# A change to a kernel

A Trainium2 kernel in Tile. Each change is traced through the code before it is run; then its result is given, and at the end why.

## The inputs

From the reference program:

~~~python
kernel_name = 'mk_conv_preact_d4_conv_nhwc128_e787d1'
~~~

The reference program's inputs, by name, type and shape:

~~~text
x: float32 [2, 128, 128, 128]
L0_conv_Wq: float32 [128, 128]
L0_conv_bq: float32 [128]
L0_conv_Wk: float32 [128, 128]
L0_conv_bk: float32 [128]
L0_conv_Wv: float32 [128, 128]
L0_conv_bv: float32 [128]
L0_conv_Wp: float32 [128, 128]
L0_conv_bp: float32 [128]
L0_conv_bias_table: float32 [2209, 4]
L1_conv_w1: float32 [128, 128, 16, 2]
L1_conv_w2: float32 [128, 128, 16, 2]
L1_conv_ff_w0: float32 [128, 512]
L1_conv_ff_b0: float32 [512]
L1_conv_ff_w1: float32 [512, 128]
L1_conv_ff_b1: float32 [128]
L1_conv_ln_g: float32 [128]
L1_conv_ln_b: float32 [128]
L2_conv_Wf: float32 [128, 128]
L2_conv_bf: float32 [128]
L2_conv_Wi: float32 [128, 128]
L2_conv_bi: float32 [128]
L2_conv_Wd: float32 [128, 128]
L2_conv_bd: float32 [128]
L2_conv_A_real: float32 [64, 7, 7]
L2_conv_A_imag: float32 [64, 7, 7]
L2_conv_B_real: float32 [64, 7, 7]
L2_conv_B_imag: float32 [64, 7, 7]
L3_conv_W_in: float32 [512, 128]
L3_conv_conv_w: float32 [256, 1, 3, 3]
L3_conv_conv_b: float32 [256]
L3_conv_x_proj_w: float32 [4, 40, 256]
L3_conv_dt_proj_w: float32 [4, 256, 8]
L3_conv_dt_proj_b: float32 [4, 256]
L3_conv_A_logs: float32 [1024, 16]
L3_conv_Ds: float32 [1024]
L3_conv_ln_w: float32 [256]
L3_conv_ln_b: float32 [256]
L3_conv_W_out: float32 [128, 256]
~~~

## The kernel

This version passes the check below. Parts that the changes do not touch are left out, as marked.

~~~python
import math
from contextlib import ExitStack, contextmanager
import numpy as np
import concourse.bass as bass
import concourse.tile as tile
from concourse import mybir
F32 = mybir.dt.float32
AF = mybir.ActivationFunctionType
ALU = mybir.AluOpType
PSUM = bass.MemoryType.PSUM
DRAM = bass.MemoryType.DRAM
P = 128
NB = 2
C = 128
HW = 128
NTOK = HW * HW
def cols_of(handle, n, offset=0):
    return bass.AP(handle.tensor, handle.offset + offset, [[1, P], [P, n // P]])
def rows_of(handle, n, offset=0):
    return bass.AP(handle.tensor, handle.offset + offset, [[0, P], [1, n]])
class Consts:
    def __init__(self, ctx, tc, ins):
        nc = tc.nc
        pool = ctx.enter_context(tc.tile_pool(name="consts", bufs=1))
        self.ident = pool.tile([P, P], F32, name="ident")
        nc.sync.dma_start(self.ident, ins["c_ident"])
# ... lines 27 to 32 left out
def rsqrt_of(nc, out, in_, eps, mhalf):
    nc.gpsimd.tensor_scalar(out, in_, eps, None, ALU.add)
    nc.gpsimd.tensor_tensor(out, out, mhalf, ALU.pow)
def group_affine(tc, cs, small, psum, stats, scale, shift, tag, ps_tag="gn_ps"):
# ... lines 37 to 46 left out
    nc.vector.scalar_tensor_tensor(var, dev, dev, mv[:, 1:2], ALU.mult, ALU.add)
# ... lines 48 to 52 left out
    nc.vector.tensor_scalar(shift, mean, scale, -1.0, ALU.mult, ALU.mult)
def halves_affine(tc, cs, small, psum, stats, scale, shift, tag):
    nc = tc.nc
    n = stats.shape[1] // 2
# ... lines 57 to 59 left out
    nc.vector.tensor_tensor(low, cs.group[:, 0:half], cs.group[:, half:P], ALU.add)
    nc.vector.tensor_scalar(low, low, 0.5, None, ALU.mult)
# ... lines 62 to 79 left out
    nc.vector.tensor_tensor(dev, dev, dev, ALU.mult)
    nc.vector.tensor_tensor(dev, dev, mv[:, :, 1], ALU.add)
# ... lines 82 to 84 left out
    nc.vector.tensor_scalar(shift, mean, scale, -1.0, ALU.mult, ALU.mult)
# ... lines 86 to 96 left out
        prev = last.get(i.engine)
        if prev is not None:
            tc.add_manual_dep(
                i, prev.name,
                mybir.DependencyInfo(mybir.DependencyClass.NoSync, mybir.DependencyReason.DATA),
                reason="in_order",
            )
        last[i.engine] = i
def layer0(tc, cs, ins, x, x1, stats1):
    nc = tc.nc
# ... lines 107 to 112 stand in the diff
        w = pool("l0_w", 1)
        one = pool("l0_one", 1)
        two = pool("l0_two", 2)
        three = pool("l0_three", 3)
        ps_s = pool("l0_ps_s", 1, space=PSUM)
        ps_t = pool("l0_ps_t", 2, space=PSUM)
        ps_o = pool("l0_ps_o", 1, space=PSUM)
        ps_m = pool("l0_ps_m", 1, space=PSUM)
        wt = {}
        for k in ("q", "k", "v", "p"):
            wt[k] = w.tile([P, P], F32, name=f"w{k}T")
            nc.sync.dma_start(wt[k], ins[f"w{k}T"])
        bcol = {}
# ... lines 126 to 146 stand in the diff
        nc.sync.dma_start(bprow, rows_of(ins["L0_conv_bp"], P))
        rowps = ps_m.tile([P, 512], F32, name="rowps", tag="misc")
        nc.tensor.matmul(rowps[:, 0:P], bvx, wt["p"], start=True, stop=True)
        rowb = w.tile([P, P], F32, name="rowb")
        nc.vector.tensor_tensor(rowb, rowps[:, 0:P], bprow, ALU.add)
# ... lines 152 to 158 stand in the diff
            xl = two.tile([P, 8, C], F32, name=f"xl_{b}_{blk}", tag="xl")
            nc.sync.dma_start(xl, x[b, blk * 8 : blk * 8 + 8].rearrange("r w c -> w r c"))
            stats[b, blk] = xl
        def stats_group(b, blk, g, ps, tag):
            xl = stats[b, blk]
            tps = ps.tile([P, 4, P], F32, name=f"xt_{b}_{blk}_{g}", tag=tag)
            for j in range(4):
                nc.tensor.transpose(tps[:, j, :], xl[:, 4 * g + j, :], cs.ident)
            nc.vector.bn_stats(stats[b][:, blk * 2 + g, :], tps.rearrange("p a b -> p (a b)"))
        def normalise(b):
            sc = one.tile([P, 1], F32, name=f"sc0_{b}", tag=f"sc0_{b}")
            sh = one.tile([P, 1], F32, name=f"sh0_{b}", tag=f"sh0_{b}")
            group_affine(tc, cs, two, ps_m, stats[b], sc, sh, f"l0_{b}", "misc")
            affine[b] = (sc, sh)
        def strip_load(b, k, half):
            r0 = 16 * k - 8 + 8 * half
            flip = r0 < 0 or r0 >= HW
            if flip:
                r0 = 1 if r0 < 0 else HW - 9
# ... lines 178 to 184 stand in the diff
            sc, sh = affine[b]
            tps = ps.tile([P, 4, P], F32, name=f"xq_{b}_{k}_{half}_{g}", tag=tag)
            for j in range(4):
# ... lines 188 to 211 stand in the diff
            for half in range(2):
                strip_load(b, k, half)
                for g in range(2):
                    strip_group(b, k, half, g, ps_t, "tps")
# ... lines 216 to 221 stand in the diff
            b, wh, ww = wins[m]
            r0, c0 = wh * WS, ww * WS
            v = held.setdefault(m, {})
            xres = two.tile([P, 2, C], F32, name=f"xres_{m}", tag="xres")
            for qt in range(2):
                nc.sync.dma_start(
                    xres[:, qt, :], x[b, r0 + 8 * qt : r0 + 8 * qt + 8, c0 : c0 + WS, :]
                )
            nc.gpsimd.tensor_tensor(
# ... lines 231 to 288 stand in the diff
        def biased(u, g, h):
            m, qt = divmod(u, 2)
            v = held[m]
            if g == 0 and h == 0:
                v["s", qt] = two.tile([P, NH, 1024], F32, name=f"s_{u}", tag="s")
# ... lines 294 to 302 stand in the diff
        def exponentials(u):
            m, qt = divmod(u, 2)
            v = held[m]
            s, nm = v["s", qt], v["nm", qt]
            nc.vector.tensor_tensor(nm[:, 2, :], nm[:, 0, :], nm[:, 1, :], ALU.min)
            for h in range(NH):
                nc.scalar.activation(
                    s[:, h, :], s[:, h, :], AF.Exp, bias=nm[:, 2, h : h + 1], scale=-1.0,
                    accum_out=v["sums"][:, qt, h : h + 1],
                )
        def turn(u, c):
# ... lines 314 to 316 left out
            if c == 0:
                v["pT", qt] = two.tile([P, NH, 8, P], F32, name=f"pT_{u}", tag="pT")
            tps = ps_t.tile([P, 4, P], F32, name=f"tps_{u}_{c}", tag="tps")
            for j in range(4):
                k0 = (4 * g + j) * P
                nc.tensor.transpose(tps[:, j, :], v["s", qt][:, h, k0 : k0 + P], cs.ident)
            dst = v["pT", qt][:, h, 4 * g : 4 * g + 4, :]
            if g == 0 and h < 3:
                nc.vector.tensor_copy(dst, tps)
            else:
                nc.scalar.copy(dst, tps)
        def outputs(u):
            m, qt = divmod(u, 2)
            v = held[m]
# ... lines 331 to 341 stand in the diff
            v = held[m]
            rec = two.tile([P, 2, NH], F32, name=f"rec_{m}", tag="rec")
            nc.vector.reciprocal(rec, v["sums"])
            recx = two.tile([P, 2, P], F32, name=f"recx_{m}", tag="recx")
            for qt in range(2):
                nc.gpsimd.tensor_copy(
                    recx[:, qt, :].rearrange("p (h d) -> p h d", d=HD),
                    rec[:, qt, :].unsqueeze(2).to_broadcast([P, NH, HD]),
                )
            v["recx"] = recx
        def spread(m):
# ... lines 353 to 361 stand in the diff
            v["rT"] = rT
        def weighted(m):
            v = held[m]
            aT = two.tile([P, 256], F32, name=f"aT_{m}", tag="aT")
            nc.vector.tensor_tensor(
                turned(aT), v["ops"].rearrange("p (a q) -> p a q", q=P),
                v["rT"].rearrange("p (a q) -> p a q", q=P), ALU.mult,
            )
            v["aT"] = aT
        def project(m):
            b, wh, ww = wins[m]
            r0, c0 = wh * WS, ww * WS
            v = held[m]
            pps = ps_m.tile([P, 512], F32, name=f"pps_{m}", tag="misc")
            for qt in range(2):
                nc.tensor.matmul(
                    pps[:, qt * P : (qt + 1) * P], v["aT"][:, qt * P : (qt + 1) * P], wt["p"],
# ... lines 379 to 381 left out
            nc.vector.tensor_tensor(
                xo, pps[:, 0:256].rearrange("p (a c) -> p a c", c=C), v["xres"], ALU.add
            )
            for qt in range(2):
                nc.sync.dma_start(
                    x1[b, r0 + 8 * qt : r0 + 8 * qt + 8, c0 : c0 + WS, :], xo[:, qt, :]
                )
            v["xo"] = xo
        def measure(m):
            b, wh, ww = wins[m]
            v = held.pop(m)
            xps = ps_m.tile([P, 512], F32, name=f"xps_{m}", tag="misc")
            for qt in range(2):
                nc.tensor.transpose(xps[:, qt * P : (qt + 1) * P], v["xo"][:, qt, :], cs.ident)
            nc.vector.bn_stats(stats1[b][:, wh * NW + ww, :], xps[:, 0:256])
        def background(u):
            m, qt = divmod(u, 2)
            b, wh, ww = wins[m]
            t = 2 * ww + qt
            k = wh + 2
            if k <= NW:
                if t in (0, 2):
                    strip_load(b, k, t // 2)
                if 1 <= t <= 4:
                    strip_group(b, k, (t - 1) // 2, (t - 1) % 2, ps_m, "misc")
# ... lines 407 to 410 left out
            if b + 1 < NB:
                if k <= NW:
                    if t == 11:
                        stats_load(b + 1, 2 * wh)
                    if t == 12:
                        stats_load(b + 1, 2 * wh + 1)
                    if 12 <= t:
                        j = t - 12
                        stats_group(b + 1, 2 * wh + j // 2, j % 2, ps_m, "misc")
                else:
# ... lines 421 to 423 left out
                        stats_load(b + 1, 15)
                    if 1 <= t <= 4:
                        stats_group(b + 1, 14 + (t - 1) // 2, (t - 1) % 2, ps_m, "misc")
                    if t == 6:
                        normalise(b + 1)
                    if t in (6, 8):
                        strip_load(b + 1, 0, (t - 6) // 2)
                    if 7 <= t <= 10:
                        strip_group(b + 1, 0, (t - 7) // 2, (t - 7) % 2, ps_m, "misc")
                    if t == 11:
# ... lines 434 to 439 stand in the diff
                stats_load(0, blk)
                for g in range(2):
                    stats_group(0, blk, g, ps_t, "tps")
            normalise(0)
# ... lines 444 to 453 stand in the diff
                ahead = 0 <= u + 1 < slots
                if qt == 1 and ahead and (m + 1) % (NW * NW) == 0 and m >= 0:
# ... lines 456 to 466 stand in the diff
                if first:
                    weighted(m - 1)
                if second:
                    reciprocals(m)
                if ahead:
                    scores(u + 1, 0)
                for i in range(4):
                    if ahead:
                        biased(u + 1, 0, i)
                    if live:
# ... lines 477 to 484 stand in the diff
                    scores(u + 1, 1)
                for i in range(4):
                    if ahead:
                        biased(u + 1, 1, i)
                    if live and i < 3:
                        turn(u, 5 + i)
                if qt == 0 and 0 <= m < len(wins):
# ... lines 492 to 505 stand in the diff
                    measure(m - 1)
                if live:
                    background(u)
def layer1(tc, cs, ins, x1, x2, stats1, stats2):
    nc = tc.nc
    NM, NCOMP, HID = 16, 32, 512
    with ExitStack() as ctx:
        pool = lambda name, bufs, **kw: ctx.enter_context(tc.tile_pool(name=name, bufs=bufs, **kw))
        w = pool("l1_w", 1)
        gtp = pool("l1_gt", 1)
        small = pool("l1_small", 2)
# ... lines 517 to 535 left out
        sc = w.tile([P, NB], F32, name="sc1")
        sh = w.tile([P, NB], F32, name="sh1")
        with tc.tile_pool(name="l1_gn_ps", bufs=1, space=PSUM) as gps:
            for b in range(NB):
                group_affine(tc, cs, small, gps, stats1[b], sc[:, b : b + 1], sh[:, b : b + 1], f"l1_{b}")
        sh0 = w.tile([P, NB], F32, name="sh1m0")
        nc.vector.tensor_scalar(sh0, sh, math.sqrt(HW), None, ALU.mult)
        for b in range(NB):
            gts = []
            with tc.tile_pool(name=f"l1_x_{b}", bufs=3) as xpool, \
                 tc.tile_pool(name=f"l1_f_{b}", bufs=2) as fpool, \
                 tc.tile_pool(name=f"l1_psa_{b}", bufs=2, space=PSUM) as psa:
                for d in range(2):
                    f = fpool.tile([P, 48, HW], F32, name=f"f_{b}_{d}", tag="f")
                    for blk in range(8):
                        n0 = blk * 16
                        xl = xpool.tile([P, 16, C], F32, name=f"xd_{b}_{d}_{blk}", tag="xd")
                        if d == 0:
                            nc.sync.dma_start(xl, x1[b, n0 : n0 + 16].rearrange("h w c -> w h c"))
                        else:
                            nc.sync.dma_start(xl, x1[b, :, n0 : n0 + 16, :])
                        for g in range(2):
# ... lines 558 to 562 left out
                            n1 = n0 + 8 * g
                            nc.scalar.activation(
                                f[:, :, n1 : n1 + 8].rearrange("c k n -> c n k"), fps,
                                AF.Copy, scale=sc[:, b : b + 1],
                            )
                    nc.vector.tensor_scalar(f[:, 0, :], f[:, 0, :], sh0[:, b : b + 1], None, ALU.add)
                    gm = fpool.tile([P, HW, NCOMP], F32, name=f"gm_{b}_{d}", tag="gm")
                    for k in range(NM):
                        wr, wi = wsp[d][:, :, k, 0], wsp[d][:, :, k, 1]
                        fr, fi, nfi = f[:, k, :], f[:, NM + k, :], f[:, 2 * NM + k, :]
                        mps = psa.tile([P, 2, HW], F32, name=f"mps_{b}_{d}_{k}", tag="mps")
# ... lines 574 to 581 left out
                    for g in range(8):
                        tps = psa.tile([P, 4, P], F32, name=f"gtp_{b}_{d}_{g}", tag="gtps")
                        for j in range(4):
                            n0 = 4 * (4 * g + j)
                            nc.tensor.transpose(
                                tps[:, j, :], gm[:, n0 : n0 + 4, :].rearrange("o n k -> o (n k)"), cs.ident
                            )
                        if g % 2:
                            nc.vector.tensor_copy(gt[:, 4 * g : 4 * g + 4, :], tps)
                        else:
                            nc.scalar.copy(gt[:, 4 * g : 4 * g + 4, :], tps)
                    gts.append(gt)
            with tc.tile_pool(name=f"l1_acc_{b}", bufs=1) as accp, \
                 tc.tile_pool(name=f"l1_m_{b}", bufs=2) as mp, \
                 tc.tile_pool(name=f"l1_psb_{b}", bufs=2, space=PSUM) as psb, \
                 tc.tile_pool(name=f"l1_psc_{b}", bufs=1, space=PSUM) as psc:
                acc = accp.tile([P, HW, HW], F32, name=f"acc_{b}")
                for d in (1, 0):
                    for g in range(32):
                        ips = psb.tile([P, 4, HW], F32, name=f"ips_{b}_{d}_{g}", tag="ips")
# ... lines 602 to 604 left out
                        if d == 1:
                            nc.scalar.copy(
                                acc[:, :, 4 * g : 4 * g + 4].rearrange("o h w -> o w h"), ips
                            )
                        else:
                            part = acc[:, 4 * g : 4 * g + 4, :]
                            nc.vector.tensor_tensor(part, part, ips, ALU.add)
                for tb in range(32):
# ... lines 613 to 616 left out
                    src = acc[:, 4 * tb : 4 * tb + 4, :].rearrange("o h w -> o (h w)")
                    for j in range(4):
                        hps = psb.tile([P, 512], F32, name=f"hps_{t}_{j}", tag="hps")
                        nc.tensor.matmul(hps, fw0[:, j * P : (j + 1) * P], src, start=True, stop=True)
                        nc.scalar.activation(h1[:, j, :], hps, AF.Relu, bias=fb0[:, j : j + 1])
                    ops = psb.tile([P, 4, C], F32, name=f"ops1_{t}", tag="ops1")
                    for r in range(4):
                        for j in range(4):
                            nc.tensor.matmul(
                                ops[:, r, :], h1[:, j, r * P : (r + 1) * P], fw1[:, j, :],
# ... lines 627 to 630 left out
                    nc.vector.tensor_tensor(h2, ops, wide(rows["ff_b1"]), ALU.add)
# ... lines 632 to 638 left out
                    for r in range(4):
                        nc.vector.tensor_scalar(
                            h2[:, r, :], h2[:, r, :], mv[:, r, 0:1], rstd[:, r : r + 1],
                            ALU.subtract, ALU.mult,
                        )
                    nc.gpsimd.tensor_tensor(xr, xr, wide(rows["ln_b"]), ALU.add)
                    nc.vector.tensor_tensor(h2, h2, wide(rows["ln_g"]), ALU.mult)
                    xo = mp.tile([P, 4, C], F32, name=f"xo1_{t}", tag="xo1")
                    nc.vector.tensor_tensor(xo, h2, xr, ALU.add)
                    xps = psc.tile([P, 4, P], F32, name=f"xps1_{t}", tag="xps1")
                    for r in range(4):
                        nc.tensor.transpose(xps[:, r, :], xo[:, r, :], cs.ident)
# ... lines 651 to 653 left out
                    nc.scalar.copy(xT, xps)
                    nc.sync.dma_start(x2[b, :, 512 * tb : 512 * tb + 512], xT)
def layer2(tc, cs, ins, x2, x3, stats2, stats3):
    nc = tc.nc
    HC = C // 2
    N = 512
    STEPS = HW * HW // (2 * N)
    with ExitStack() as ctx:
        pool = lambda name, bufs, **kw: ctx.enter_context(tc.tile_pool(name=name, bufs=bufs, **kw))
        w = pool("l2_w", 1)
        one = pool("l2_one", 1)
        two = pool("l2_two", 2)
        three = pool("l2_three", 3)
        wcat = w.tile([P, 3, C], F32, name="wcat")
        bcol = w.tile([P, 3, 2], F32, name="bcol")
        for j, k in enumerate("fid"):
            nc.scalar.dma_start(wcat[:, j, :], ins[f"L2_conv_W{k}"])
            h = ins[f"L2_conv_b{k}"]
            for p0 in (0, HC):
                nc.scalar.dma_start(
                    bcol[p0 : p0 + HC, j, :], bass.AP(h.tensor, h.offset, [[1, HC], [HC, 2]])
# ... lines 675 to 680 left out
        nc.vector.tensor_scalar(minus, cs.ident, -1.0, None, ALU.mult)
        ker = w.tile([P, 2, 2, HC], F32, name="ker")
        nc.gpsimd.memset(ker, 0.0)
        for j, k in enumerate("AB"):
# ... lines 685 to 690 left out
            nc.vector.tensor_scalar(ker[64:113, j, 1, :], ker[64:113, j, 1, :], -1.0, None, ALU.mult)
        aff = w.tile([P, 2, NB, 2], F32, name="aff")
        wg = w.tile([P, NB, 3, C], F32, name="wg")
        bias = w.tile([P, NB, 3, 2], F32, name="bias")
        with tc.tile_pool(name="l2_gn_ps", bufs=1, space=PSUM) as gps:
            for b in range(NB):
# ... lines 697 to 700 left out
                for r in range(2):
                    cols = slice(r * HC, (r + 1) * HC)
                    for p0 in (0, HC):
                        nc.tensor.matmul(
                            aps[p0 : p0 + HC, r, :], cs.ident[:, cols], st, start=True, stop=True
                        )
                        for j in range(3):
                            nc.tensor.matmul(
                                bps[p0 : p0 + HC, j, r : r + 1], wcat[:, j, cols], st[:, 1:2],
# ... lines 710 to 712 left out
                nc.vector.tensor_tensor(bias[:, b], bcol, bps, ALU.add)
                nc.vector.tensor_scalar(bias[:, b, 0], bias[:, b, 0], 2.0, None, ALU.add)
                nc.vector.tensor_scalar(wg[:, b], wcat, st[:, 0:1], None, ALU.mult)
# ... lines 716 to 718 left out
        halves = ((0, 0), (HC, 1))
        held = {}
# ... lines 721 to 727 left out
        def tile_of(i, name, shape, pl=one, tag=None):
            held.setdefault(i, {})[name] = t = pl.tile(shape, F32, name=f"{name}_{i}", tag=tag or f"l2{name}")
            return t
        D, W, H = [P, 2, NB, N], [P, NB, N], [P, N]
        def load(i):
            xT = tile_of(i, "xT", [P, NB, 2 * N], two)
            p0 = 2 * N * i
            for b in range(NB):
                nc.sync.dma_start(xT[:, b, :], x2[b, :, p0 : p0 + 2 * N])
            tab = tile_of(i, "tab", [P, 2 * N])
            nc.sync.dma_start(tab, ins["c_fft"][:, p0 : p0 + 2 * N])
        def load_halves(i):
            xh = tile_of(i, "xh", D, three)
            for q, h in halves:
                p0 = 2 * N * i + N * h
                for r in range(2):
                    nc.sync.dma_start(
                        xh[q : q + HC, r],
                        x2[:, r * HC : (r + 1) * HC, p0 : p0 + N].rearrange("b c n -> c b n"),
                    )
        def store(i):
            xh = held[i]["xh"]
            for q, h in halves:
                p0 = 2 * N * i + N * h
                for r in range(2):
                    nc.sync.dma_start(
                        x3[:, r * HC : (r + 1) * HC, p0 : p0 + N].rearrange("b c n -> c b n"),
                        xh[q : q + HC, r],
                    )
        def kernels(i, j, name):
            ps = tile_of(i, name, [P, 2, N], ps_a, "l2aps")
            for r in range(2):
                for q, h in halves:
                    nc.tensor.matmul(
                        ps[q : q + HC, r, :], ker[:, j, r, :], held[i]["tab"][:, h * N : (h + 1) * N],
# ... lines 763 to 765 left out
        def gate(i, j, r):
            ps = tile_of(i, f"g{j}{r}", W, ps_g, "l2gps")
            for b in range(NB):
                for q, h in halves:
# ... lines 770 to 773 left out
        def gated(i, j, r, out, func):
            for b in range(NB):
                A.activation(out[:, r, b], held[i][f"g{j}{r}"][:, b], func, bias=bias[:, b, j, r : r + 1])
        def front(i):
# ... lines 778 to 781 left out
            def a2():
                V.tensor_tensor(tile_of(i, "mag", H), h("sq")[:, 0], h("sq")[:, 1], ALU.add)
            def a3():
                A.activation(h("mag"), h("mag"), AF.Sqrt, bias=eps_col)
            def a4():
                V.tensor_scalar(tile_of(i, "rec", H), h("mag"), 1e-8, None, ALU.add)
# ... lines 788 to 791 left out
            def a7():
                V.scalar_tensor_tensor(h("rec"), h("mag"), 0.95, h("rec"), ALU.mult, ALU.mult)
            def a8():
                V.tensor_tensor(tile_of(i, "ar", [P, 2, N], two), h("aps"), over(h("rec"), 2), ALU.mult)
            def a9():
                A.activation(tile_of(i, "sq", [P, 2, N]), h("ar"), AF.Square)
            def a10():
                V.tensor_tensor(tile_of(i, "al", H, two), h("sq")[:, 0], h("sq")[:, 1], ALU.add)
                kernels(i, 1, "bps")
            def a11():
                A.copy(tile_of(i, "br", [P, 2, N]), h("bps"))
# ... lines 803 to 822 left out
            def d4(r):
                if r == 0:
                    tile_of(i, "up", D)
                A.activation(h("up")[:, r], h("e")[:, r], AF.Identity, bias=one_col)
# ... lines 827 to 830 left out
            def c5():
                V.scalar_tensor_tensor(h("e"), h("up"), -1.0, h("e"), ALU.add, ALU.subtract)
            def d6(r):
                ps = tile_of(i, f"sp{r}", W, ps_s, "l2sps")
                for b in range(NB):
                    nc.tensor.matmul(ps[:, b], cs.ident, h("s")[:, r, b], start=True, stop=False)
                    nc.tensor.matmul(ps[:, b], cs.ident, h("ln")[:, r, b], start=False, stop=False)
                    nc.tensor.matmul(ps[:, b], minus, h("e")[:, r, b], start=False, stop=True)
            def d7(r):
                V.scalar_tensor_tensor(h("ig")[:, r], h(f"sp{r}"), 0.1, h("ig")[:, r], ALU.mult, ALU.mult)
            def n1(r):
                if r == 0:
                    tile_of(i, "xn", D, tag="l2up")
                for b in range(NB):
                    A.activation(
                        h("xn")[:, r, b], h("xh")[:, r, b], AF.Identity,
                        scale=aff[:, r, b, 0:1], bias=aff[:, r, b, 1:2],
                    )
            def v1():
                V.tensor_tensor(tile_of(i, "v", D, two), h("xn"), both(h("br")[:, 0]), ALU.mult)
            def v2():
                V.tensor_tensor(h("xn"), h("xn"), both(h("br")[:, 1]), ALU.mult)
            def v3():
                V.tensor_tensor(h("v")[:, 0], h("v")[:, 0], h("xn")[:, 1], ALU.subtract)
            def v4():
                V.tensor_tensor(h("v")[:, 1], h("v")[:, 1], h("xn")[:, 0], ALU.add)
            def v5():
                V.tensor_tensor(h("v"), h("v"), h("ig"), ALU.mult)
            g = lambda j, r: (lambda: gate(i, j, r))
            k = lambda f, r: (lambda: f(r))
            return [
# ... lines 862 to 864 left out
                a8, g(0, 1), a9, k(n1, 0), k(f1, 1), a10, a11, k(n1, 1), v1, v2, v3, v4, v5,
            ]
        def back(i):
# ... lines 868 to 875 left out
            M, AD, SU = ALU.mult, ALU.add, ALU.subtract
            def last(r):
                ps = tile_of(i, f"xs{r}", W, ps_s, "l2sps")
                for n in range(NB):
                    nc.tensor.matmul(ps[:, n], cs.ident, v["xh"][:, r, n], start=True, stop=False)
                    nc.tensor.matmul(ps[:, n], cs.ident, v["hv"][:, r, n], start=False, stop=False)
                    nc.tensor.matmul(ps[:, n], cs.ident, v["m1"][:, r, n], start=False, stop=True)
                A.copy(v["xh"][:, r], ps)
# ... lines 884 to 948 left out
def layer3_conv(tc, cs, ins, x3, xs, xst, sc, sh):
# ... lines 950 to 952 left out
    with ExitStack() as ctx:
        pool = lambda name, bufs, **kw: ctx.enter_context(tc.tile_pool(name=name, bufs=bufs, **kw))
        w = pool("l3a_w", 1)
        two = pool("l3a_two", 2)
        three = pool("l3a_three", 3)
# ... lines 958 to 968 left out
        nc.vector.tensor_tensor(
            cw, cw, win.unsqueeze(1).to_broadcast([P, most, 256]), ALU.mult
        )
        for b in range(NB):
            for hg in range(4):
# ... lines 974 to 981 left out
                end = min(32 * hg + 33, HW)
                while r < end:
                    n = min(8, end - r)
                    xl = two.tile([P, 8, HW], F32, name=f"x3l_{b}_{hg}_{r}", tag="x3l")
                    nc.sync.dma_start(
                        xl[:, 0:n, :].rearrange("c r w -> c (r w)"), x3[b, :, r * HW : (r + n) * HW]
                    )
                    p0 = r - 32 * hg + 1
                    nc.scalar.activation(
                        xpad[:, p0 : p0 + n, 1:129], xl[:, 0:n, :], AF.Identity,
                        bias=sh[:, b : b + 1], scale=sc[:, b : b + 1],
                    )
                    r += n
                xw = []
                for e in range(2):
                    t = f"{b}_{hg}_{e}"
                    ep = slice(e * P, (e + 1) * P)
                    xz = three.tile([P, 34, 130], F32, name=f"xz_{t}", tag="xz")
                    nc.gpsimd.memset(xz[:, :, 0:1], 0.0)
                    nc.gpsimd.memset(xz[:, :, 129:130], 0.0)
                    for r in range(0, 34, 4):
                        n = min(4, 34 - r)
                        zps = ps_z.tile([P, 4, HW], F32, name=f"zps_{t}_{r}", tag="zps")
# ... lines 1005 to 1008 left out
                        nc.scalar.copy(xz[:, r : r + n, 1:129], zps[:, 0:n, :])
                    xwe = three.tile([P, 4, 32, 32], F32, name=f"xw_{t}", tag="xw")
                    xw.append(xwe)
                    for g in range(4):
                        cps = ps_c.tile([P, 8, HW], F32, name=f"cps_{t}_{g}", tag="cps")
# ... lines 1014 to 1035 left out
                for wg in range(4):
# ... lines 1037 to 1047 left out
                    for g in range(4):
                        tps = ps_t.tile([P, 2, 2, P], F32, name=f"xtps_{t}_{g}", tag="x3t")
# ... lines 1050 to 1061 left out
def layer3_scan(tc, cs, ins, xs, xst, yc, ys):
    nc = tc.nc
    NS, DR, NX, T = 16, 8, 40, 512
    with ExitStack() as ctx:
        pool = lambda name, bufs, **kw: ctx.enter_context(tc.tile_pool(name=name, bufs=bufs, **kw))
        w = pool("l3b_w", 1)
        one = pool("l3b_one", 1)
        two = pool("l3b_two", 2)
        three = pool("l3b_three", 3)
# ... lines 1071 to 1074 left out
        ps_m = pool("l3b_ps_m", 3, space=PSUM)
# ... lines 1076 to 1110 left out
        held = {}
# ... lines 1112 to 1122 left out
        def load_u(i):
# ... lines 1124 to 1127 left out
            if k % 2:
                cols = px.rearrange("(h t w) d -> w h t d", h=32, w=4)
# ... lines 1130 to 1171 left out
                ps = ps_m.tile([P, T], F32, name=f"dtps_{tag_of(i)}_{e}", tag="misc")
# ... lines 1173 to 1214 left out
        def spread(i):
# ... lines 1216 to 1220 left out
            for n in range(4):
                src = bass.AP(dd.tensor, dd.offset, [[T, 32], [32 * T, 8], [1, T]])
# ... lines 1223 to 1225 left out
            for n in range(4):
                src = bass.AP(cd.tensor, cd.offset + n * T, [[0, 32], [4 * T, 4], [1, T]])
                nc.sync.dma_start(cb[32 * n : 32 * n + 32], src)
            v["db"], v["cb"] = db, cb
        def turn(g):
            def f(i):
                v = held[i]
                tps = ps_m.tile([P, 2, 2, P], F32, name=f"dltps_{tag_of(i)}_{g}", tag="misc")
                for j in range(2):
                    for e in range(2):
                        p0 = (2 * g + j) * P
# ... lines 1237 to 1276 left out
        def unturn(g):
            def f(i):
# ... lines 1279 to 1284 left out
                tps = ps_m.tile([P, 2, 2, P], F32, name=f"ytps_{tag_of(i)}_{g}", tag="misc")
                for j in range(2):
                    for e in range(2):
                        p0 = (2 * g + j) * P
# ... lines 1289 to 1351 left out
        def sums(g):
# ... lines 1353 to 1355 left out
            if q == 0:
                v.setdefault("yps", {})[e] = ps_y.tile(
# ... lines 1358 to 1365 left out
        def tiles(g):
# ... lines 1367 to 1374 left out
            c0 = 8 * q + 4 * e
# ... lines 1376 to 1404 left out
        slots = 8 * len(parts)
# ... lines 1406 to 1425 left out
def layer3_out(tc, cs, ins, x3, ys, out, sc, sh):
    nc = tc.nc
    D = 256
    T = 4 * HW
    with ExitStack() as ctx:
        pool = lambda name, bufs, **kw: ctx.enter_context(tc.tile_pool(name=name, bufs=bufs, **kw))
        w = pool("l3c_w", 1)
        two = pool("l3c_two", 2)
# ... lines 1434 to 1443 left out
        held = {}
# ... lines 1445 to 1491 left out
        def weigh(m):
            v = held[m]
            yT = two.tile([P, 2, T], F32, name=f"yT_{m}", tag="yT")
            for e in range(2):
# ... lines 1496 to 1500 left out
                nc.scalar.activation(
                    yT[:, e, :], yps.rearrange("c r w -> c (r w)"), AF.Identity,
                    bias=lnb[:, e : e + 1], scale=lnw[:, e : e + 1],
# ... lines 1504 to 1506 left out
        def project(m):
            v = held.pop(m)
            b, it = divmod(m, 32)
            ops = ps.tile([P, 4, C], F32, name=f"ops3_{m}", tag="ops3")
# ... lines 1511 to 1526 left out
def program(tc, ins, out):
    nc = tc.nc
    with ExitStack() as ctx:
        dram = ctx.enter_context(tc.tile_pool(name="scratch", bufs=1, space=DRAM))
        cs = Consts(ctx, tc, ins)
        keep = ctx.enter_context(tc.tile_pool(name="keep", bufs=1))
# ... lines 1533 to 1545 left out
        sc = keep.tile([P, NB], F32, name="sc3")
        sh = keep.tile([P, NB], F32, name="sh3")
# ... lines 1548 to 1561 left out
    two = np.where(k == 0, 1.0, 2.0)
# ... lines 1563 to 1587 left out
def laid_out(inputs):
# ... lines 1589 to 1592 left out
    tab = g("L0_conv_bias_table")
# ... lines 1594 to 1624 left out
~~~

## The check

Each version is built for the chip and then run in the instruction-level simulator with its race detector on. The run must end, and the outputs must be finite and agree with the reference within bounds. A version can fail by a data race, a semaphore race, a deadlock, NaN or inf, wrong values, a read of memory that it has not written, or a refusal by the build. The simulator fills memory that was never written with NaN and refuses most reads of bytes that still belong to an earlier tile. Tile gives a tile its slot at its first write; tiles of one tag take their slots in the order in which the code first writes them, while other ready work may be reordered; a deadlock over slots is found when the kernel is built.

## Change 1, to the kernel above

~~~diff
--- before.py
+++ after.py
@@ -107,6 +107,7 @@
     NH, HD, WS, HS = 4, 32, 16, 8
     HP = HW + 2 * HS
     NW = HW // WS
+    NC = HP // WS
     qscale = HD ** -0.5
     with ExitStack() as ctx:
         pool = lambda name, bufs, **kw: ctx.enter_context(tc.tile_pool(name=name, bufs=bufs, **kw))
@@ -126,21 +127,19 @@
         for k in ("q", "k", "v"):
             bcol[k] = w.tile([P, 1], F32, name=f"b{k}col")
             nc.sync.dma_start(bcol[k], cols_of(ins[f"L0_conv_b{k}"], P))
-        bias = w.tile([P, 2, NH, 1024], F32, name="relbias")
+        BR = 36
+        bias = w.tile([P, NH, 2, BR, WS], F32, name="relbias")
         tab = ins["table_rev"]
-        for qt in range(2):
-            for h in range(NH):
-                for r in range(4):
-                    ry = HS + 4 * qt + r
+        for h in range(NH):
+            for r in range(4):
+                for a in range(2):
                     src = bass.AP(
                         tab.tensor,
-                        tab.offset + h * tab.shape[1] + 736 - 31 - 47 * ry,
-                        [[1, 32], [47, 32], [1, 32]],
+                        tab.offset + h * tab.shape[1] + 736 - 31 - 47 * (HS + 4 + r) + WS * a,
+                        [[1, 32], [47, BR], [1, WS]],
                     )
                     p0 = 96 - 32 * r
-                    nc.scalar.dma_start(
-                        bias[p0 : p0 + 32, qt, h, :].rearrange("p (a b) -> p a b", b=32), src
-                    )
+                    nc.scalar.dma_start(bias[p0 : p0 + 32, h, a], src)
         bvx = w.tile([P, P], F32, name="bvx")
         nc.vector.tensor_copy(bvx, bcol["v"].to_broadcast([P, P]))
         bprow = w.tile([P, P], F32, name="bprow")
@@ -152,7 +151,7 @@
         def turned(a):
             return a.rearrange("p (a q) -> p a q", q=P)[:, :, ::-1]
         stats, affine = {}, {}
-        xs_, kc = {}, {}
+        xs_, kc, vs = {}, {}, {}
         def stats_load(b, blk):
             if blk == 0:
                 stats[b] = one.tile([P, 32, 6], F32, name=f"st0_{b}", tag=f"st0_{b}")
@@ -178,7 +177,7 @@
             xl = two.tile([P, 8, C], F32, name=f"xs_{b}_{k}_{half}", tag="xl")
             nc.sync.dma_start(xl, x[b, r0 : r0 + 8].rearrange("r w c -> w r c"))
             if half == 0:
-                xs_[b, k] = three.tile([P, WS, HP], F32, name=f"xp_{b}_{k}", tag="xp")
+                xs_[b, k] = three.tile([P, NC, WS, WS], F32, name=f"xp_{b}_{k}", tag="xp")
             xs_[b, k, half] = (xl, flip)
         def strip_group(b, k, half, g, ps, tag):
             xl, flip = xs_[b, k, half]
@@ -188,24 +187,27 @@
                 r = 4 * g + j
                 nc.tensor.transpose(tps[:, j, :], xl[:, 7 - r if flip else r, :], cs.ident)
             r = 8 * half + 4 * g
-            nc.vector.tensor_scalar(
-                xs_[b, k][:, r : r + 4, HS : HS + HW], tps, sc, sh, ALU.mult, ALU.add
-            )
+            for n in range(2):
+                src = tps.rearrange("p r (c n w) -> p c r n w", n=2, w=HS)[:, :, :, n]
+                dst = xs_[b, k][:, n : n + NW, r : r + 4, HS * (1 - n) : HS * (2 - n)]
+                nc.vector.tensor_scalar(dst, src, sc, sh, ALU.mult, ALU.add)
         def strip_sides(b, k):
             xp = xs_[b, k]
-            nc.gpsimd.tensor_copy(xp[:, :, 0:HS], xp[:, :, 2 * HS : HS : -1])
-            nc.gpsimd.tensor_copy(xp[:, :, HS + HW : HP], xp[:, :, HP - 10 : HP - 18 : -1])
+            nc.gpsimd.tensor_copy(xp[:, 0, :, 1:HS], xp[:, 0, :, WS - 1 : HS : -1])
+            nc.gpsimd.tensor_copy(xp[:, 0, :, 0:1], xp[:, 1, :, 0:1])
+            nc.gpsimd.tensor_copy(xp[:, NW, :, HS : WS - 1], xp[:, NW, :, HS - 2 :: -1])
+            nc.gpsimd.tensor_copy(xp[:, NW, :, WS - 1 : WS], xp[:, NW - 1, :, WS - 1 : WS])
         def keys(b, k, j):
             if j == 0:
-                kc[b, k] = three.tile([P, WS, HP], F32, name=f"kc_{b}_{k}", tag="kc")
+                kc[b, k] = three.tile([P, NC, WS, WS], F32, name=f"kc_{b}_{k}", tag="kc")
             cols = slice(384 * j, 384 * j + 384)
             kps = ps_m.tile([P, 512], F32, name=f"kps_{b}_{k}_{j}", tag="misc")
             nc.tensor.matmul(
-                kps[:, 0:384], wt["k"], xs_[b, k].rearrange("p a b -> p (a b)")[:, cols],
+                kps[:, 0:384], wt["k"], xs_[b, k].rearrange("p a r c -> p (a r c)")[:, cols],
                 start=True, stop=True,
             )
             nc.vector.tensor_scalar(
-                kc[b, k].rearrange("p a b -> p (a b)")[:, cols], kps[:, 0:384],
+                kc[b, k].rearrange("p a r c -> p (a r c)")[:, cols], kps[:, 0:384],
                 bcol["k"], None, ALU.add,
             )
         def strip_now(b, k):
@@ -216,6 +218,22 @@
             strip_sides(b, k)
             for j in range(6):
                 keys(b, k, j)
+            for j in range(5):
+                values(b, k, j)
+        def values(b, k, j):
+            if j == 0:
+                vs[b, k] = three.tile([P, 2 * NC, P], F32, name=f"v_{b}_{k}", tag="v")
+            n0, n1 = 4 * j, min(4 * j + 4, 2 * NC)
+            xp = xs_[b, k].rearrange("p a r c -> p (a r c)")
+            vps = ps_m.tile([P, 512], F32, name=f"vps_{b}_{k}_{j}", tag="misc")
+            for n in range(n0, n1):
+                nc.tensor.matmul(
+                    vps[:, (n - n0) * P : (n - n0 + 1) * P], xp[:, n * P : (n + 1) * P], wt["v"],
+                    start=True, stop=True,
+                )
+            (nc.scalar.copy if j % 2 else nc.vector.tensor_copy)(
+                vs[b, k][:, n0:n1, :].rearrange("p n c -> p (n c)"), vps[:, 0 : (n1 - n0) * P]
+            )
         wins = [(b, wh, ww) for b in range(NB) for wh in range(NW) for ww in range(NW)]
         held = {}
         def residual(m):
@@ -231,58 +249,36 @@
                 xres, xres, rowb.unsqueeze(1).to_broadcast([P, 2, C]), ALU.add
             )
             v["xres"] = xres
-        def pixels(m):
-            b, wh, ww = wins[m]
-            c0 = ww * WS
-            v = held.setdefault(m, {})
-            xw = one.tile([P, 2, 512], F32, name=f"xw_{m}", tag="xw")
-            for g in range(2):
-                nc.gpsimd.tensor_copy(
-                    xw[:, g].rearrange("p (a b) -> p a b", b=32), xs_[b, wh + g][:, :, c0 : c0 + 32]
-                )
-            v["xw"] = xw
         def queries(m):
             b, wh, ww = wins[m]
-            c0 = ww * WS
             v = held.setdefault(m, {})
             qps = ps_m.tile([P, 512], F32, name=f"qps_{m}", tag="misc")
+            halves = qps[:, 0:256].rearrange("p (g r n c) -> p g n r c", g=2, r=HS, n=2)
             for g in range(2):
-                nc.tensor.matmul(
-                    qps[:, P * g : P * g + P], wt["q"],
-                    xs_[b, wh + g][:, 8 - 8 * g : 16 - 8 * g, c0 + HS : c0 + HS + WS],
-                    start=True, stop=True,
-                )
+                for n in range(2):
+                    nc.tensor.matmul(
+                        halves[:, g, n], wt["q"],
+                        xs_[b, wh + g][
+                            :, ww + n, 8 - 8 * g : 16 - 8 * g, HS * (1 - n) : HS * (2 - n)
+                        ],
+                        start=True, stop=True,
+                    )
             qT = two.tile([P, 256], F32, name=f"qT_{m}", tag="qT")
             nc.vector.tensor_scalar(
                 turned(qT), qps[:, 0:256].rearrange("p (a q) -> p a q", q=P),
                 bcol["q"], qscale, ALU.add, ALU.mult,
             )
             v["qT"] = qT
-        def values(m, g):
-            v = held[m]
-            if g == 0:
-                v["v"] = two.tile([P, 8, P], F32, name=f"v_{m}", tag="v")
-            vps = ps_m.tile([P, 512], F32, name=f"vps_{m}_{g}", tag="misc")
-            for j in range(4):
-                nc.tensor.matmul(
-                    vps[:, j * P : (j + 1) * P], v["xw"][:, g, j * P : (j + 1) * P], wt["v"],
-                    start=True, stop=True,
-                )
-            if g == 0:
-                nc.scalar.copy(v["v"][:, 0:4, :], vps)
-            else:
-                nc.vector.tensor_copy(v["v"][:, 4:8, :], vps)
         def scores(u, g):
             m, qt = divmod(u, 2)
             b, wh, ww = wins[m]
-            c0 = ww * WS
             v = held[m]
             v["sps", qt, g] = []
             for h in range(NH):
                 hp = slice(HD * h, HD * h + HD)
                 sps = ps_s.tile([P, 512], F32, name=f"sps_{u}_{g}_{h}", tag=f"sps{h}")
                 nc.tensor.matmul(
-                    sps, v["qT"][hp, qt * P : (qt + 1) * P], kc[b, wh + g][hp, :, c0 : c0 + 32],
+                    sps, v["qT"][hp, qt * P : (qt + 1) * P], kc[b, wh + g][hp, ww : ww + 2].rearrange("p a r c -> p (a r c)"),
                     start=True, stop=True,
                 )
                 v["sps", qt, g].append(sps)
@@ -294,9 +290,11 @@
                 v["nm", qt] = two.tile([P, 3, NH], F32, name=f"nm_{u}", tag="nm")
                 if qt == 0:
                     v["sums"] = two.tile([P, 2, NH], F32, name=f"sums_{m}", tag="sums")
-            cols = slice(512 * g, 512 * g + 512)
+            blocks = lambda a: a.rearrange("p (a n) -> p a n", a=2)
+            r0 = 4 * (1 - qt) + WS * g
             nc.vector.tensor_tensor_reduce(
-                v["s", qt][:, h, cols], v["sps", qt, g][h], bias[:, qt, h, cols],
+                blocks(v["s", qt][:, h, 512 * g : 512 * g + 512]), blocks(v["sps", qt, g][h]),
+                bias[:, h, :, r0 : r0 + WS, :].rearrange("p a r c -> p a (r c)"),
                 op0=ALU.add, op1=ALU.min, scale=-1.0, scalar=3.0e38,
                 accum_out=v["nm", qt][:, g, h : h + 1],
             )
@@ -331,11 +329,13 @@
             if qt == 0:
                 v["ops"] = ps_o.tile([P, 256], F32, name=f"ops_{m}", tag="ops")
             pT = v["pT", qt]
+            b, wh, ww = wins[m]
             for j in range(8):
+                vb = vs[b, wh + j // 4][:, 2 * ww + j % 4]
                 for h in range(NH):
                     hp = slice(HD * h, HD * h + HD)
                     nc.tensor.matmul(
-                        v["ops"][hp, qt * P : (qt + 1) * P], v["v"][:, j, hp], pT[:, h, j, :],
+                        v["ops"][hp, qt * P : (qt + 1) * P], vb[:, hp], pT[:, h, j, :],
                         start=(j == 0), stop=(j == 7),
                     )
         def reciprocals(m):
@@ -353,9 +353,8 @@
             v = held[m]
             rps = ps_m.tile([P, 512], F32, name=f"rps_{m}", tag="misc")
             for qt in range(2):
-                nc.tensor.matmul(
-                    rps[:, qt * P : (qt + 1) * P], v["recx"][:, qt, :], cs.ident,
-                    start=True, stop=True,
+                nc.tensor.transpose(
+                    rps[:, qt * P : (qt + 1) * P], v["recx"][:, qt, :], cs.ident
                 )
             rT = two.tile([P, 256], F32, name=f"rT_{m}", tag="rT")
             nc.scalar.copy(rT, rps[:, 0:256])
@@ -434,6 +433,13 @@
                         strip_sides(b + 1, 0)
                     if 12 <= t <= 14:
                         keys(b + 1, 0, t - 12)
+        def row_values(m):
+            b, wh, ww = wins[m]
+            k = wh + 2
+            if k <= NW and ww >= 3:
+                values(b, k, ww - 3)
+            if k > NW and b + 1 < NB and ww >= 6:
+                values(b + 1, 0, ww - 6)
         slots = 2 * len(wins)
         with in_order(tc):
             for blk in range(16):
@@ -444,10 +450,7 @@
             strip_now(0, 0)
             strip_now(0, 1)
             residual(0)
-            pixels(0)
             queries(0)
-            values(0, 0)
-            values(0, 1)
             for u in range(-1, slots + 3):
                 m, qt = divmod(u, 2)
                 live = 0 <= u < slots
@@ -456,11 +459,10 @@
                     b = wins[m + 1][0]
                     for j in (3, 4, 5):
                         keys(b, 0, j)
+                    for j in (2, 3, 4):
+                        values(b, 0, j)
                     strip_now(b, 1)
-                    pixels(m + 1)
                     queries(m + 1)
-                    values(m + 1, 0)
-                    values(m + 1, 1)
                 edge = lambda n: n < len(wins) and n % (NW * NW) != 0
                 first = qt == 0 and 1 <= m <= len(wins)
                 second = qt == 1 and 0 <= m < len(wins)
@@ -477,8 +479,8 @@
                         turn(u, i)
                 if first:
                     project(m - 1)
-                if second and edge(m + 1):
-                    values(m + 1, 0)
+                if second:
+                    row_values(m)
                 if live:
                     turn(u, 4)
                 if ahead:
@@ -492,14 +494,11 @@
                     if m + 1 < len(wins):
                         residual(m + 1)
                     if edge(m + 1):
-                        pixels(m + 1)
                         queries(m + 1)
                 if second:
                     spread(m)
                 if ahead:
                     exponentials(u + 1)
-                if second and edge(m + 1):
-                    values(m + 1, 1)
                 if live:
                     outputs(u)
                 if first:
~~~

### Trace

**Step 1. Inventory, in diff order.**
- `NC = HP // WS` = 144/16 = 9.
- `relbias`: from [P,2,4,1024] to [P,4,2,36,16], loaded by 32 DMAs.
- New dict `vs`.
- `xp` tile: [P,16,144] becomes [P,9,16,16], tag "xp", 3 slots.
- `strip_group` makes two tensor_scalar writes. `strip_sides` makes four gpsimd copies.
- `kc` takes the same blocked shape.
- New `values(b, k, j)`: tile tag "v" moves to pool `three`, [P,18,128], with PSUM tag "misc". `strip_now` calls it five times.
- `pixels` and the old `values(m, g)` go. `queries` makes four strided matmuls.
- `scores`, `biased` and `outputs` read the blocked layouts.
- `spread` uses a transpose.
- New `row_values(m)`; the main loop calls it, and the batch boundary calls `values(b, 0, 2..4)`.

**Step 2. Does the relbias table hold the same numbers?** The old offset was 705 − 47·(8+4qt+r) + i + 47·row + col. The new read at table row R = 4(1−qt)+row gives 705 − 47·(12+r) + 47·(4−4qt+row) + 16a + c, which reduces to the same value. `r0 + WS` is at most 4+16+16 = 36 = BR. Extremes: r=3 starts at 0; r=0 ends at 141+31+1645+16+15 = 1848, and the old end was 329+31+1457+31 = 1848. Values and bounds both agree.

**Step 3. Are all bytes of `xp` written, in the right place?** Image column 16c+8n+w belongs at padded column 16c+8n+w+8. For n=0 that is block c, columns 8..15; for n=1, block c+1, columns 0..7. `dst` takes `n : n + NW` and `HS * (1 - n) : HS * (2 - n)`, as needed. The left pad wants padded j from 16−j: j=1..7 come from block 0 columns 15..9, and j=0 from block 1 column 0. The right pad wants 136+j from 134−j: block 8 columns 6..0, then block 7 column 15. The slices `HS - 2 :: -1` and `XP[NW-1] ... WS - 1 : WS` (in the code, `xp[:, NW - 1, :, WS - 1 : WS]`) say exactly that. Sources and destinations are disjoint, and each copy stays in its partitions. SBUF operands on gpsimd are legal.

**Step 4. Do keys, scores and values agree on key order?** `kc[...][hp, ww : ww + 2]` flattens contiguously to 512 as (a r c). `biased` views the scores as [P,2,256] and the bias as (r c) with a stride of 576 between blocks; the shapes match. Chunk j of `pT` is strip j//4, block ww + (j%4)//2, row half j%2. `vs[b, wh + j // 4][:, 2 * ww + j % 4]` is that chunk. For j=4 of `values`, n runs 16..17 and the copy takes 256 columns. The order is consistent.

**Step 5. `queries`.** Output index g·128+r·16+n·8+c is the old pixel order, and the input columns are blocks ww and ww+1 as before. Each of the four matmuls is a closed group on disjoint columns of one bank; per the Trainium skill's PSUM page, a first matmul clears bits over the bank, not data. Nothing accumulates, so nothing is lost. The `spread` transpose of fp32 `recx` against the identity gives the same product.

**Step 6. Space.** relbias shrinks by 14336 B, `xw` by 4096 B and the old v by 8192 B; the new v is 3·9216 = 27648 B. Net growth is 1024 B per partition. That is small, and the full total depends on lines left out.

**Step 7. Are values made before `outputs` reads them?** In row wh, `row_values` runs at qt=1 for ww=3..7, giving j=0..4 of strip wh+2. The strip groups end at t=4 and the first values call is at t=7; the strip_sides call for this branch is in lines left out. For the next batch, j=0,1 come at ww=6,7 (t=13,15), after `strip_sides(b + 1, 0)` at t=11, and j=2,3,4 at the boundary. Producers are complete.

**Step 8. Do three slots of tag "v" suffice?** In a middle row, wh=3, the new tile is (0,5). Live ones are (0,3) and (0,4); (0,2) was last read by `outputs` of row 2, issued well before ww=3 of row 3. That works. At wh=7, ww=6, tile (1,0) takes the slot of (0,6), whose last reader is row 6. That also works, leaving (0,7), (0,8) and (1,0) in the slots.

Now the boundary: u=127, m=63, qt=1, `ahead` true, (63+1)%64 = 0. At the top of the iteration `strip_now(b, 1)` with b=1 reaches `values(1, 1, 0)`, whose copy is the first write of a fourth tile, (1,1). Which slot is free? (0,7) must go. Its readers include window 63: wh=7, `vb = vs[b, wh + j // 4]` for j=0..3. `outputs(126)` was issued in the previous iteration, but `outputs(127)` comes later in this iteration, at `if live: outputs(u)`. (0,8) is likewise still to be read, and (1,0) is needed by the next batch.

**Step 9. Can later work overtake and free the slot?** The whole loop is under `with in_order(tc)`, which adds a dependency from each instruction to the previous one on its engine. The copy for j=0 is on VectorE and waits for the release of (0,7), hence for PE matmuls of `outputs(127)`. On PE those stand behind `values(1, 1, 1)`, whose `vps` needs the single "misc" bank of `ps_m` (`pool("l0_ps_m", 1, ...)`) that the blocked copy must first read. Besides, `outputs(127)` needs `pT` from `turn(127, ...)`, some of whose copies are VectorE instructions after the blocked one. The cycle closes twice.

**Step 10. Do the other three-slot tags show the same at u=127?** `xp` (1,1) replaces (0,7), last read by `queries(63)`, issued at u=124 (m=62, qt=0). `kc` (1,1) replaces (0,7), last read by `scores(127, ...)`, issued at u=126. Both are already issued, so only "v", whose reader runs a slot later than the scores, is stuck.

**Step 11. Weighing.** The arithmetic and layouts hold. The slot cycle at the batch boundary lies in the fixed per-engine order, so it is met on every schedule, and slot deadlocks are found at the build. The forecast is a deadlock over tag "v", with (1,1) waiting for (0,7).

Verdict before the run: it deadlocks (chance of passing: 4 in 100).

### Result

The version deadlocked.

~~~text
DeadlockException: Deadlock detected!
Tile vps_1_1_1_18098 (needed by I-18099, InstMatmult from kernel.py::230) is waiting for a slot of tag 'misc' of pool 'l0_ps_m' (bufs=1); all of that tag's slots are held by vps_1_1_0_18092.
Tile v_1_1_18091 (needed by I-18097, InstTensorCopy from kernel.py::234) is waiting for a slot of tag 'v' of pool 'l0_three' (bufs=3); all of that tag's slots are held by v_0_7_12576, v_0_8_14769, v_1_0_17789.
If the tiles on a line above must be live at the same time, raise bufs= for their tag or give some of them another tag.
  line 1620, in kernel: with tile.TileContext(nc) as tc:
~~~

## Trying a fix

Steps 8 and 9 found it: `v_1_1` waits on `v_0_7`, `v_0_8`, `v_1_0`, and `vps_1_1_1` waits on `vps_1_1_0`, whose copy is blocked. The repair moves strip (1, 1)'s values behind `outputs(127)`, needing no fourth slot.

~~~diff
--- before.py
+++ after.py
@@ -219,6 +219,4 @@
             for j in range(6):
                 keys(b, k, j)
-            for j in range(5):
-                values(b, k, j)
         def values(b, k, j):
             if j == 0:
@@ -450,4 +448,7 @@
             strip_now(0, 0)
             strip_now(0, 1)
+            for k in range(2):
+                for j in range(5):
+                    values(0, k, j)
             residual(0)
             queries(0)
@@ -502,4 +503,7 @@
                 if live:
                     outputs(u)
+                if qt == 1 and ahead and (m + 1) % (NW * NW) == 0 and m >= 0:
+                    for j in range(5):
+                        values(wins[m + 1][0], 1, j)
                 if first:
                     measure(m - 1)
~~~

After `outputs(127)` every reader of `v_0_7` and `v_0_8` is already issued, so `v_1_1` gets a slot, and its five groups stand before `outputs(128)`, the first reader. `xp` (1, 1) is still held then. Tile counts and bytes do not change. What remains is the 1024 B growth of the change itself, the left-out `strip_sides` timing, and numerical faults that the build failure hid; none looks likely. Chance of passing: 88 in 100.

The patched version passed the check.

The run confirms the move of strip (1, 1)'s values for the simulator; the patched version was not run on a chip. It cures the fault: `outputs(127)` now precedes the write that replaces `v_0_7`. It gives up issuing that strip's value matmuls before unit 127's last work. A fourth slot for tag "v" would be another place, at 9216 B more per partition, untried.

## Why change 1 failed

A tag with bufs=3 cannot give a fourth tile a slot before the last reader of one of its three tiles has been issued. Here `in_order`, which keeps each engine in code order, held the readers of `v_0_7` behind work that itself waited for the slot. The rule follows from the code and the message. The kernel before the change kept v per window in `two`, and at the boundary only window 63's tile was live, so the second slot was free.

On a chip. The build stops while the instructions are being ordered, so no program exists and nothing reaches a chip.

The trace in hindsight. The forecast was right, and steps 8 and 9 decided it. The byte counts of step 6, the table bounds of step 2 and the issue points of step 10 hold when recounted. Step 7 left one `strip_sides` call to lines left out, and step 6 left the space total open. The patched version's pass settles both doubts for this check, since those lines stay the same there.

To carry over. When a per-window tile becomes a per-strip tile in a rotating tag, find for each new tile the last reader of the tile it replaces, above all at a batch boundary, and check that neither that reader nor anything it needs must wait for the new tile's first write. Placing the reader before that write in the code is the simple way; a later reader is also safe when nothing it depends on, the order of each engine included, stands behind the write.
